# Reordered step schedule of the software-pipelined memory-fusion phase, with two PE ring waits restated

A Trainium2 kernel in raw Bass, reviewed for correctness before it was run.

## The reference

~~~python
import numpy as np
import jax
import jax.numpy as jnp
def _softmax(x, axis=-1):
    return jax.nn.softmax(x, axis=axis)
def _gelu(x):
    return jax.nn.gelu(x, approximate=True)
def _silu(x):
    return jax.nn.silu(x)
def _sigmoid(x):
    return jax.nn.sigmoid(x)
def _layernorm(x, axis=-1, eps=1e-05):
    m = jnp.mean(x, axis=axis, keepdims=True)
    v = jnp.var(x, axis=axis, keepdims=True)
    return (x - m) / jnp.sqrt(v + eps)
def _scatter_add(tgt, idx, src, axis=0):
    return tgt.at[idx].add(src)
def _segment_sum(src, seg, n):
    return jax.ops.segment_sum(src, seg, n)
kernel_name = 'mk_xattn_seq_d2_seqx_r8_a9d9ee'
def setup_inputs(seed: int=0):
    np.random.seed(seed)
    _w = jnp.asarray
    def _rec_inputs():
        import jax
        import jax.numpy as jnp
        _rk = jax.random.key(seed)
        x = 7.22e-05 + 1 * jax.random.normal(jax.random.fold_in(_rk, 1), (8, 256, 256), jnp.float32)
        _lenS = 256 - jax.random.randint(jax.random.fold_in(_rk, 7), (8,), 0, max(1, 256 // 4) + 1, jnp.int32)
        _lenS2 = 1601 - jax.random.randint(jax.random.fold_in(_rk, 8), (8,), 0, max(1, 1601 // 4) + 1, jnp.int32)
        _ctx_1024P = jax.random.normal(jax.random.fold_in(_rk, 11), (8, 16, 128), jnp.float32)
        _ctx_1024c = jax.random.dirichlet(jax.random.fold_in(_rk, 511), 0.3 * jnp.ones((16,), jnp.float32), (8, 1601))
        _ctx_1024t = jnp.einsum('bsk,bkd->bsd', _ctx_1024c, _ctx_1024P)
        _ctx_1024t = _ctx_1024t * jax.lax.rsqrt(jnp.mean(jnp.square(_ctx_1024t)) + 1e-12) * 0.953939
        ctx_1024 = -0.000514642 + 1.00011 * (_ctx_1024t + 0.3 * jax.random.normal(jax.random.fold_in(_rk, 611), (8, 1601, 128), jnp.float32))
        pos_1xS = jnp.broadcast_to(jnp.arange(256, dtype=jnp.int32), (1, 256))
        _validS = jnp.arange(256)[None, :] < _lenS[:, None]
        _validS2 = jnp.arange(1601)[None, :] < _lenS2[:, None]
        _causal = jnp.tril(jnp.ones((256, 256), dtype=bool))
        mask_BxS_ik0 = jnp.where(jnp.broadcast_to(_validS[:, :], (8, 256)), 0, 1).astype(jnp.int32)
        return (x, ctx_1024, pos_1xS, mask_BxS_ik0)
    x, ctx_1024, pos_1xS, mask_BxS_ik0 = _rec_inputs()
    def _L0_xattn_setup():
        import jax, jax.numpy as jnp
        import numpy as np
        H = 256
        NH = 16
        HD = H // NH
        CH = 128
        CC = 128
        CHD = CC // NH
        I = 688
        B = 2
        L = 256
        LE = 128
        EPS = 1e-06
        def rms_norm(x, w):
            xf = x.astype(jnp.float32)
            var = jnp.mean(xf * xf, axis=-1, keepdims=True)
            return (w * (xf * jax.lax.rsqrt(var + EPS))).astype(x.dtype)
        def expert_mask(tt):
            vm = jnp.zeros(tt.shape, dtype=bool)
            vm = vm.at[:, :-1].set((tt[:, :-1] == 1) & (tt[:, 1:] == 1))
            return vm
        def rotate_half(x):
            d = x.shape[-1] // 2
            return jnp.concatenate([-x[..., d:], x[..., :d]], axis=-1)
        def apply_rotary(q, k, position_ids, seq_len):
            inv = 1.0 / 10000.0 ** (jnp.arange(0, HD, 2, dtype=jnp.float32) / HD)
            t = jnp.arange(seq_len, dtype=jnp.float32)
            freqs = jnp.outer(t, inv)
            emb = jnp.concatenate([freqs, freqs], axis=-1)
            cos = jnp.cos(emb)[position_ids][:, None].astype(q.dtype)
            sin = jnp.sin(emb)[position_ids][:, None].astype(q.dtype)
            return (q * cos + rotate_half(q) * sin, k * cos + rotate_half(k) * sin)
        def sdpa(q, k, v, causal):
            scale = 1.0 / np.sqrt(q.shape[-1])
            scores = jnp.einsum('bhqd,bhkd->bhqk', q * scale, k)
            if causal:
                mask = jnp.tril(jnp.ones((q.shape[-2], k.shape[-2]), dtype=bool))
                scores = jnp.where(mask, scores, jnp.finfo(jnp.float32).min)
            p = jax.nn.softmax(scores.astype(jnp.float32), axis=-1).astype(q.dtype)
            return jnp.einsum('bhqk,bhkd->bhqd', p, v)
        def heads(x, nh, hd):
            b, l, _ = x.shape
            return x.reshape(b, l, nh, hd).transpose(0, 2, 1, 3)
        key = jax.random.key(seed)
        ks = jax.random.split(key, 20)
        s = 0.02
        f32 = jnp.float32
        return {'hidden_states': jax.random.normal(ks[0], (B, L, H), f32), 'encoder_outputs': jax.random.normal(ks[1], (B, LE, CH), f32), 'token_type_ids': jax.random.randint(ks[2], (B, L), 0, 2, jnp.int32), 'position_ids': jnp.arange(L, dtype=jnp.int32)[None, :], 'ln_in_w': jnp.ones((H,), f32), 'ln_post_attn_w': jnp.ones((H,), f32), 'ln_post_cross_w': jnp.ones((H,), f32), 'v_qkv': jax.random.normal(ks[3], (H, 3 * H), f32) * s, 'l_qkv': jax.random.normal(ks[4], (H, 3 * H), f32) * s, 'v_dense': jax.random.normal(ks[5], (H, H), f32) * s, 'l_dense': jax.random.normal(ks[6], (H, H), f32) * s, 'cq_w': jax.random.normal(ks[7], (H, CC), f32) * s, 'ckv_w': jax.random.normal(ks[8], (CH, 2 * CC), f32) * s, 'cdense_w': jax.random.normal(ks[9], (CC, H), f32) * s, 'v_gate': jax.random.normal(ks[10], (H, I), f32) * s, 'v_up': jax.random.normal(ks[11], (H, I), f32) * s, 'v_down': jax.random.normal(ks[12], (I, H), f32) * s, 'l_gate': jax.random.normal(ks[13], (H, I), f32) * s, 'l_up': jax.random.normal(ks[14], (H, I), f32) * s, 'l_down': jax.random.normal(ks[15], (I, H), f32) * s}
    _L0_xattn_all = _L0_xattn_setup()
    _L0_xattn_in = {k: v for k, v in _L0_xattn_all.items() if k in ('ln_in_w', 'ln_post_attn_w', 'ln_post_cross_w', 'v_qkv', 'l_qkv', 'v_dense', 'l_dense', 'cq_w', 'ckv_w', 'cdense_w', 'v_gate', 'v_up', 'v_down', 'l_gate', 'l_up', 'l_down')}
    del _L0_xattn_all
    def _L1_xattn_setup():
        import jax, jax.numpy as jnp
        import numpy as np
        EPS = 1e-06
        def _rmsnorm(x, w):
            var = jnp.mean(jnp.square(x), axis=-1, keepdims=True)
            return x * jax.lax.rsqrt(var + EPS) * w
        key = jax.random.key(seed)
        ks = jax.random.split(key, 6)
        B, N, M = (4, 512, 256)
        d_model, memory_dim = (256, 128)
        hidden_states = jax.random.normal(ks[0], (B, N, d_model), dtype=jnp.float32)
        memory = jax.random.normal(ks[1], (B, M, memory_dim), dtype=jnp.float32)
        W_mem = jax.random.normal(ks[2], (d_model, memory_dim), dtype=jnp.float32) / np.sqrt(memory_dim)
        W_gate = jax.random.normal(ks[3], (d_model, 2 * d_model), dtype=jnp.float32) / np.sqrt(2 * d_model)
        b_gate = jax.random.normal(ks[4], (d_model,), dtype=jnp.float32) * 0.01
        norm_w = jnp.ones((d_model,), dtype=jnp.float32)
        return {'hidden_states': hidden_states, 'memory': memory, 'W_mem': W_mem, 'W_gate': W_gate, 'b_gate': b_gate, 'norm_w': norm_w}
    _L1_xattn_all = _L1_xattn_setup()
    _L1_xattn_in = {k: v for k, v in _L1_xattn_all.items() if k in ('W_mem', 'W_gate', 'b_gate', 'norm_w')}
    del _L1_xattn_all
    return {'x': x, 'ctx_1024': ctx_1024, 'pos_1xS': pos_1xS, 'mask_BxS_ik0': mask_BxS_ik0, 'L0_xattn_ln_in_w': _L0_xattn_in['ln_in_w'], 'L0_xattn_ln_post_attn_w': _L0_xattn_in['ln_post_attn_w'], 'L0_xattn_ln_post_cross_w': _L0_xattn_in['ln_post_cross_w'], 'L0_xattn_v_qkv': _L0_xattn_in['v_qkv'], 'L0_xattn_l_qkv': _L0_xattn_in['l_qkv'], 'L0_xattn_v_dense': _L0_xattn_in['v_dense'], 'L0_xattn_l_dense': _L0_xattn_in['l_dense'], 'L0_xattn_cq_w': _L0_xattn_in['cq_w'], 'L0_xattn_ckv_w': _L0_xattn_in['ckv_w'], 'L0_xattn_cdense_w': _L0_xattn_in['cdense_w'], 'L0_xattn_v_gate': _L0_xattn_in['v_gate'], 'L0_xattn_v_up': _L0_xattn_in['v_up'], 'L0_xattn_v_down': _L0_xattn_in['v_down'], 'L0_xattn_l_gate': _L0_xattn_in['l_gate'], 'L0_xattn_l_up': _L0_xattn_in['l_up'], 'L0_xattn_l_down': _L0_xattn_in['l_down'], 'L1_xattn_W_mem': _L1_xattn_in['W_mem'], 'L1_xattn_W_gate': _L1_xattn_in['W_gate'], 'L1_xattn_b_gate': _L1_xattn_in['b_gate'], 'L1_xattn_norm_w': _L1_xattn_in['norm_w']}
def reference(x, ctx_1024, pos_1xS, mask_BxS_ik0, L0_xattn_ln_in_w, L0_xattn_ln_post_attn_w, L0_xattn_ln_post_cross_w, L0_xattn_v_qkv, L0_xattn_l_qkv, L0_xattn_v_dense, L0_xattn_l_dense, L0_xattn_cq_w, L0_xattn_ckv_w, L0_xattn_cdense_w, L0_xattn_v_gate, L0_xattn_v_up, L0_xattn_v_down, L0_xattn_l_gate, L0_xattn_l_up, L0_xattn_l_down, L1_xattn_W_mem, L1_xattn_W_gate, L1_xattn_b_gate, L1_xattn_norm_w):
    import jax
    import jax.numpy as jnp
    def _L0_xattn_ref(hidden_states, encoder_outputs, token_type_ids, position_ids, ln_in_w, ln_post_attn_w, ln_post_cross_w, v_qkv, l_qkv, v_dense, l_dense, cq_w, ckv_w, cdense_w, v_gate, v_up, v_down, l_gate, l_up, l_down):
        import jax, jax.numpy as jnp
        import numpy as np
        H = 256
        NH = 16
        HD = H // NH
        CH = 128
        CC = 128
        CHD = CC // NH
        I = 688
        B = 2
        L = 256
        LE = 128
        EPS = 1e-06
        def rms_norm(x, w):
            xf = x.astype(jnp.float32)
            var = jnp.mean(xf * xf, axis=-1, keepdims=True)
            return (w * (xf * jax.lax.rsqrt(var + EPS))).astype(x.dtype)
        def expert_mask(tt):
            vm = jnp.zeros(tt.shape, dtype=bool)
            vm = vm.at[:, :-1].set((tt[:, :-1] == 1) & (tt[:, 1:] == 1))
            return vm
        def rotate_half(x):
            d = x.shape[-1] // 2
            return jnp.concatenate([-x[..., d:], x[..., :d]], axis=-1)
        def apply_rotary(q, k, position_ids, seq_len):
            inv = 1.0 / 10000.0 ** (jnp.arange(0, HD, 2, dtype=jnp.float32) / HD)
            t = jnp.arange(seq_len, dtype=jnp.float32)
            freqs = jnp.outer(t, inv)
            emb = jnp.concatenate([freqs, freqs], axis=-1)
            cos = jnp.cos(emb)[position_ids][:, None].astype(q.dtype)
            sin = jnp.sin(emb)[position_ids][:, None].astype(q.dtype)
            return (q * cos + rotate_half(q) * sin, k * cos + rotate_half(k) * sin)
        def sdpa(q, k, v, causal):
            scale = 1.0 / np.sqrt(q.shape[-1])
            scores = jnp.einsum('bhqd,bhkd->bhqk', q * scale, k)
            if causal:
                mask = jnp.tril(jnp.ones((q.shape[-2], k.shape[-2]), dtype=bool))
                scores = jnp.where(mask, scores, jnp.finfo(jnp.float32).min)
            p = jax.nn.softmax(scores.astype(jnp.float32), axis=-1).astype(q.dtype)
            return jnp.einsum('bhqk,bhkd->bhqd', p, v)
        def heads(x, nh, hd):
            b, l, _ = x.shape
            return x.reshape(b, l, nh, hd).transpose(0, 2, 1, 3)
        b, l, _ = hidden_states.shape
        vm = expert_mask(token_type_ids)[..., None]
        residual = hidden_states
        x = rms_norm(hidden_states, ln_in_w)
        mixed = jnp.where(vm, x @ v_qkv, x @ l_qkv)
        q, k, v = jnp.split(mixed, 3, axis=-1)
        q, k, v = (heads(q, NH, HD), heads(k, NH, HD), heads(v, NH, HD))
        q, k = apply_rotary(q, k, position_ids, l)
        ctx = sdpa(q, k, v, causal=True)
        ctx = ctx.transpose(0, 2, 1, 3).reshape(b, l, H)
        attn_out = jnp.where(vm, ctx @ v_dense, ctx @ l_dense)
        hidden_states = residual + attn_out
        ci = rms_norm(hidden_states, ln_post_cross_w)
        cq = heads(ci @ cq_w, NH, CHD)
        ckv = encoder_outputs @ ckv_w
        ck, cv = jnp.split(ckv, 2, axis=-1)
        ck, cv = (heads(ck, NH, CHD), heads(cv, NH, CHD))
        cctx = sdpa(cq, ck, cv, causal=False)
        cctx = cctx.transpose(0, 2, 1, 3).reshape(b, l, CC)
        hidden_states = hidden_states + cctx @ cdense_w
        mi = rms_norm(hidden_states, ln_post_attn_w)
        v_out = jax.nn.silu(mi @ v_gate) * (mi @ v_up) @ v_down
        l_out = jax.nn.silu(mi @ l_gate) * (mi @ l_up) @ l_down
        hidden_states = hidden_states + jnp.where(vm, v_out, l_out)
        return hidden_states
    def _L1_xattn_ref(hidden_states, memory, W_mem, W_gate, b_gate, norm_w):
        import jax, jax.numpy as jnp
        import numpy as np
        EPS = 1e-06
        def _rmsnorm(x, w):
            var = jnp.mean(jnp.square(x), axis=-1, keepdims=True)
            return x * jax.lax.rsqrt(var + EPS) * w
        D = hidden_states.shape[-1]
        memory_proj = jnp.einsum('bme,de->bmd', memory, W_mem)
        scores = jnp.einsum('bnd,bmd->bnm', hidden_states, memory_proj) / jnp.sqrt(jnp.float32(D))
        attn = jax.nn.softmax(scores, axis=-1)
        memory_context = jnp.einsum('bnm,bmd->bnd', attn, memory_proj)
        gate_input = jnp.concatenate([hidden_states, memory_context], axis=-1)
        gate = jax.nn.sigmoid(jnp.einsum('bnf,df->bnd', gate_input, W_gate) + b_gate)
        fused = hidden_states + gate * memory_context
        return _rmsnorm(fused, norm_w)
    x = _L0_xattn_ref(x, ctx_1024, mask_BxS_ik0, pos_1xS, L0_xattn_ln_in_w, L0_xattn_ln_post_attn_w, L0_xattn_ln_post_cross_w, L0_xattn_v_qkv, L0_xattn_l_qkv, L0_xattn_v_dense, L0_xattn_l_dense, L0_xattn_cq_w, L0_xattn_ckv_w, L0_xattn_cdense_w, L0_xattn_v_gate, L0_xattn_v_up, L0_xattn_v_down, L0_xattn_l_gate, L0_xattn_l_up, L0_xattn_l_down)
    x = _L1_xattn_ref(x, ctx_1024, L1_xattn_W_mem, L1_xattn_W_gate, L1_xattn_b_gate, L1_xattn_norm_w)
    return x
_drawn_inputs = setup_inputs
def setup_inputs(seed=0):
    import zlib
    import numpy as np
    out = dict(_drawn_inputs(seed))
    spreads = {'L0_xattn_ln_in_w': (1.0, 0.6),
     'L0_xattn_ln_post_attn_w': (1.0, 0.6),
     'L0_xattn_ln_post_cross_w': (1.0, 0.6),
     'L1_xattn_norm_w': (1.0, 0.2)}
    factors = {'L0_xattn_v_qkv': 8.0,
     'L0_xattn_l_qkv': 3.588,
     'L0_xattn_v_dense': 8.0,
     'L0_xattn_l_dense': 3.66,
     'L0_xattn_cq_w': 64.0,
     'L0_xattn_v_gate': 5.334,
     'L0_xattn_v_up': 5.25,
     'L0_xattn_v_down': 5.265,
     'L1_xattn_b_gate': 64.0,
     'L0_xattn_ckv_w': 3.067,
     'L0_xattn_cdense_w': 3.096}
    for name, (base, spread) in spreads.items():
        noise = np.random.default_rng([zlib.crc32(name.encode()), seed]).standard_normal(out[name].shape)
        drawn = base * np.exp(spread * noise) if base else spread * noise
        out[name] = jnp.asarray(drawn.astype(out[name].dtype))
    for name, factor in factors.items():
        out[name] = (out[name] * factor).astype(out[name].dtype)
    return out
~~~

## The kernel before

This version passed the check below.

Parts that the change does not touch are left out, as marked.

~~~python
from collections import namedtuple
from contextlib import ExitStack
import numpy as np
import concourse.bass as bass
from concourse import mybir
ALU = mybir.AluOpType
ACT = mybir.ActivationFunctionType
F32 = mybir.dt.float32
F32R = mybir.dt.float32r
BF16 = mybir.dt.bfloat16
I32 = mybir.dt.int32
AX_X = mybir.AxisListType.X
P = 128
B, L, H = 8, 256, 256
LE, CH = 1601, 128
NH = 16
HD, CHD = H // NH, CH // NH
FF = 688
EPS = 1e-6
T = L // P
C = H // P
KT = (LE + P - 1) // P
LAST = LE - (KT - 1) * P
NJ = (KT + 3) // 4
EVEN = LAST + LAST % 2
MASKED = -(2.0 ** 120)
# ... lines 27 to 33 left out
NCONST = CM0 + 2 * P
# ... lines 35 to 65 left out
def allocator(nc, ctx):
    def sb(name, shape, dt=F32):
        return ctx.enter_context(nc.sbuf_tensor(name, shape, dt))
    def ps(name, shape, dt=F32):
        return ctx.enter_context(nc.psum_tensor(name, shape, dt))
    return sb, ps
def semaphores(nc, ctx, *names):
    return namedtuple("Semaphores", names)(*[ctx.enter_context(nc.semaphore(name)) for name in names])
# ... lines 74 to 81 left out
MAXIMA = [(0, 4 * i, 4) for i in range(4)] + [(1, 2 * i, 2) for i in range(8)]
def plan1(ahead, front, attend):
    out, slots = [], 0
    def put(what, k=0, slot=True):
# ... lines 86 to 142 left out
def self_attention(nc, g, io):
    with ExitStack() as ctx:
# ... lines 145 to 193 left out
        Q_ROWS, K_ROWS = 24 * 16, 12 * 16
# ... lines 195 to 421 left out
        def _(pe):
# ... lines 423 to 444 left out
            def one(g2, f, b, parts, slot0, bank0):
                for what, k, slot in PLAN1[parts][0]:
# ... lines 447 to 494 left out
                    elif what == "scores":
# ... lines 496 to 501 left out
                        scores(b, k)
                    elif what == "context":
                        if k == 0:
                            pe.wait_ge(m.v_ready, 2 * b.number + 2)
                        pe.wait_ge(m.exp_done, 8 * b.number + (4 * k + 4))
                        if k:
                            pe.wait_ge(m.ctx_ready, 2 * b.number + k)
                        context(b, k)
                    elif what == "out":
                        if k == 0:
# ... lines 512 to 517 left out
                        product(dst, terms).then_inc(m.work_ready, 1)
            def scores(b, i):
                for k in range(2):
                    h = 2 * i + k
                    for kt in range(2):
                        a = 256 * kt
                        nc.tensor.matmul(st[:, i % 2, k, a:a + 256 - 128 * kt], ks[b.parity][:, h // 2, kt * P:(kt + 1) * P],
                                         qm[b.parity][:, h, kt * P:L], start=True, stop=False, skip_group_check=True)
                        last = nc.tensor.matmul(st[:, i % 2, k, a:a + P], ident16[:, :], causal[:, P:2 * P],
                                                start=False, stop=True, skip_group_check=True)
                last.then_inc(m.st_ready, 1)
            def context(b, c):
                for what in range(2):
                    for kt in range(2):
# ... lines 532 to 540 left out
QUADS = NH // 4
ITEMS = 26
CHUNKS = 13
FRONT = 14
QC = NJ - 1
HOLD, LATE = 4, 2
def plan(front, maxima, probs):
    out, slots = [], 0
    def put(what, k, slot=True):
# ... lines 550 to 556 left out
    for s in range(steps):
        if probs:
            put("scores", s, False)
            if s == LATE:
                put("lastcol", QUADS - 1)
        if maxima:
            while done < (s + 1) * (items - hold) // steps:
                put("max", done)
                done += 1
                if done % ITEMS == 0 and done < items:
                    put("maxrow", done // ITEMS - 1, False)
                if done % ITEMS == 6 and done > ITEMS:
                    put("maxcol", done // ITEMS - 1)
        if front and s == 2:
            put("norm", 0, False)
        if front:
            while fronts < FRONT and s >= 3 * fronts + 4:
                put("front", fronts)
                fronts += 1
        if probs and s >= 2:
            put("values", s - 2, False)
    if probs:
        put("values", steps - 2, False)
        put("values", steps - 1, False)
    rest = items - done if maxima else 0
    def some(n):
        nonlocal done, rest
        for _ in range(min(n, rest)):
            put("max", done)
            done += 1
            rest -= 1
# ... lines 588 to 596 left out
    if maxima:
        put("maxrow", QUADS - 1, False)
    return out, slots
PLAN = {k: plan(*k) for k in ((1, 0, 0), (1, 1, 0), (1, 1, 1), (0, 1, 1), (0, 0, 1))}
# ... lines 601 to 618 left out
def cross_attention(nc, g, io):
    with ExitStack() as ctx:
# ... lines 621 to 648 left out
        va = [sb(f"v_cross_{s}", [P, KT, NH // 2, 2, 18]) for s in range(2)]
        mp = sb("max_parts2", [P, T, NH, NJ])
        mx = sb("max2", [P, T, NH])
        mn = sb("neg_max2", [P, T, P], F32R)
# ... lines 653 to 669 left out
        NS = QUADS * CHUNKS
        DMA = 16
# ... lines 672 to 674 left out
        def item(k):
            pair, r = divmod(k, ITEMS // 2)
            if r == ITEMS // 2 - 1:
                return pair // 2, 2 * pair, None, NJ - 1
            return pair // 2, 2 * pair + r // (T * QC), (r // QC) % T, r % QC
        def front_part(k):
            return ("x", 0) if k == 0 else ("q", 0) if k == 1 else (("t", "k", "v")[(k - 2) % 3], (k - 2) // 3)
        def slot_of(parts, what, k):
            return next(s for w, n, s in PLAN[parts][0] if (w, n) == (what, k))
        block = ctx.enter_context(nc.Block())
        @block.sync
        def _(sp):
# ... lines 687 to 692 left out
            def one(f, n, b, parts, slot0, bank0):
# ... lines 694 to 698 left out
                load_encoder(i)
                sp.wait_ge(m.work_free, slot0 + (slot_of(parts, "front", 1) + 4))
                if parts != (1, 0, 0):
                    sp.wait_ge(m.qm_ready, 4 * i)
                for blk, part in enumerate((qh, qh, ql)):
                    for quad in range(QUADS):
                        sp.dma_start(qb[32 * blk:32 * blk + 32, quad, :].bitcast(F32),
                                     part[32 * quad:32 * quad + 32, :].bitcast(F32)).then_inc(m.qb_ready, DMA)
                sp.wait_ge(m.work_free, slot0 + (slot_of(parts, "front", FRONT - 2) + 4))
                for quad in range(QUADS):
                    if parts[2]:
# ... lines 710 to 723 left out
        def _(pool):
# ... lines 725 to 732 left out
            def one(f, n, b, parts, slot0, bank0):
# ... lines 734 to 739 left out
                for what, k, slot in PLAN[parts][0]:
                    if what == "max" and k == 0:
                        pool.wait_ge(m.work_ready, slot0 + (slot + 1))
                        pool.wait_ge(m.work_free, slot0 + (slot + 3))
# ... lines 744 to 750 left out
                    elif what in ("maxcol", "lastcol"):
# ... lines 752 to 761 left out
                        pool.wait_ge(m.mrow_ready, 4 * of.number + (k + 1))
                    elif what == "front" and k == FRONT - 1 and not parts[2]:
                        for quad in range(QUADS):
                            mask_quad(f, b, parts, quad)
                        masked = QUADS
                    elif what == "scores" and parts[0] and k >= CHUNKS and k % CHUNKS == 2:
                        mask_quad(f, b, parts, k // CHUNKS - 1)
                        masked += 1
# ... lines 770 to 781 left out
        def _(act):
# ... lines 783 to 785 left out
            def one(f, n, b, parts, slot0, bank0):
# ... lines 787 to 790 left out
                for what, k, slot in PLAN[parts][0]:
                    if what == "scores":
                        act.wait_ge(m.st_ready, NS * b.number + (k + 1))
                        act.wait_ge(m.pv_done, NS * b.number + (k + 1))
# ... lines 795 to 797 left out
                    elif what == "values" and k % CHUNKS == CHUNKS - 1:
# ... lines 799 to 801 left out
                        nc.scalar.activation(accs[:, k // CHUNKS, :, :], acc[:, :, :], ACT.Copy).then_inc(m.acc_copied, 1)
                    elif what == "front":
                        front(f, parts, *front_part(k), work[:, (bank0 + slot) % 3, :], slot0 + (slot + 1))
                    elif what == "sums" and k == 1:
                        act.wait_ge(m.work_free, slot0 + (slot + 4))
                        nc.scalar.activation(cxh[:, :], cx[:, :], ACT.Copy).then_inc(m.cxh_ready, 1)
            def front(f, parts, kind, j, src, ready):
                if kind == "v":
                    return
# ... lines 811 to 828 left out
        def _(dve):
# ... lines 830 to 845 left out
            def one(f, n, b, parts, slot0, bank0):
                for what, k, slot in PLAN[parts][0]:
# ... lines 848 to 852 left out
                    if slot is not None:
                        src = work[:, (bank0 + slot) % 3, :]
                    if what == "max":
                        quad, h, t, j = item(k)
                        dve.wait_ge(m.work_ready, slot0 + (slot + 1))
# ... lines 858 to 865 left out
                    elif what in ("maxcol", "lastcol"):
# ... lines 867 to 870 left out
                        nc.vector.tensor_copy(mt[96:128, :], src[96:128, 0:L]).then_inc(m.work_free, 1)
                    elif what == "front":
                        front(f, n, parts, *front_part(k), src, slot0 + (slot + 1))
                    elif what == "sums" and k == 0:
                        dve.wait_ge(m.work_ready, slot0 + (slot + 1))
# ... lines 876 to 889 left out
            def row_maxima(n, quad, slot0, last_slot):
# ... lines 891 to 897 left out
                nc.vector.scalar_tensor_tensor(mn[:, :, 112 + 4 * quad:116 + 4 * quad], mx[:, :, hs], -1.0,
                                               mn[:, :, 96 + 4 * quad:100 + 4 * quad].bitcast(F32), ALU.mult,
                                               ALU.subtract).then_inc(m.ml_ready, 1)
            def front(f, n, parts, kind, j, src, ready):
                w = chunk_cols(j)
                if kind == "x":
# ... lines 904 to 927 left out
        def _(pe):
# ... lines 929 to 934 left out
            def one(f, n, b, parts, slot0, bank0):
                for what, k, slot in PLAN[parts][0]:
                    if slot is not None:
                        dst = work[:, (bank0 + slot) % 3, :]
                        if what not in ("sums", "out", "maxcol", "lastcol") and what != "front":
                            pe.wait_ge(m.work_free, slot0 + (slot + 1))
                    if what == "max":
                        maxima(n, k, dst)
                    elif what in ("maxcol", "lastcol"):
# ... lines 944 to 947 left out
                        last.then_inc(m.work_ready, 1)
                    elif what == "front":
                        before = slot_of(parts, "front", k - 1) if k else 0
                        front(f, *front_part(k), dst, slot0 + (slot + 1), slot0 + max(slot + 1, before + 4))
                    elif what == "scores":
                        scores(b, k)
                    elif what == "values":
                        values(b, k)
# ... lines 956 to 977 left out
            def maxima(n, k, dst):
# ... lines 979 to 991 left out
                last.then_inc(m.work_ready, 1)
            def scores(b, k):
                quad, h, j = chunk(k)
                if k % CHUNKS == 0:
# ... lines 996 to 1002 left out
            def values(b, k):
# ... lines 1004 to 1016 left out
                last.then_inc(m.pv_done, 1)
            def front(f, kind, j, dst, free, lo_ready):
                i = f.number
                tiles = chunk_tiles(j)
# ... lines 1021 to 1057 left out
FT = 6
FW = (FF + FT - 1) // FT
RING3 = 5
SLOTS3 = FT + 2 + T
def mlp(nc, g, io):
    with ExitStack() as ctx:
# ... lines 1064 to 1089 left out
        FIRST = 2
# ... lines 1091 to 1093 left out
        def iterations(eng, one):
            with eng.Fori(0, B - 1) as b:
                one(b, True)
            one(B - 1, False)
        def slot(b, n):
            return SLOTS3 * b + (FIRST + n)
# ... lines 1100 to 1102 left out
        def _(sp):
            sp.dma_start(lnw[:, :], io["L0_xattn_ln_post_attn_w"].rearrange("(c p) -> p c", p=P),
                         allow_slow_non_contiguous=True).then_inc(m.ln_loaded, 16)
            for e, x in enumerate("vl"):
                for u, name in enumerate(("gate", "up")):
                    sp.dma_start(raw_gu[:, e, u], io[f"L0_xattn_{x}_{name}"].rearrange("(c p) n -> p c n", p=P)).then_inc(m.gu_loaded, 16)
            for e, x in enumerate("vl"):
# ... lines 1110 to 1226 left out
        def _(pe):
# ... lines 1228 to 1235 left out
                    last.then_inc(m.work_ready, 1)
            def one(b, ahead):
                pe.wait_ge(m.xl_ready, 2 * b + 2)
                for i in range(FT):
                    w = width(i)
                    pe.wait_ge(m.work_free, slot(b, i) + 1)
                    if i == 0:
                        pe.wait_ge(m.work_free, SLOTS3 * b + RING3)
                    for u in range(2):
                        terms = []
                        for e in range(2):
                            for c in range(C):
                                terms += three(((gu_hi[:, e, u, c, FW * i:FW * i + w], gu_lo[:, e, u, c, FW * i:FW * i + w]),
                                                (xh[:, e, c, :], xl[:, e, c, :])))
                        for k, (stat, mv) in enumerate(terms):
                            last = nc.tensor.matmul(work[0:w, (FIRST + i) % RING3, u * L:(u + 1) * L], stat, mv,
                                                    start=(k == 0), stop=(k == len(terms) - 1))
                    last.then_inc(m.work_ready, 1)
                if ahead:
                    inputs(b + 1, slot(b, FT), FIRST + FT)
                pe.wait_ge(m.al_ready, FT * b + FT)
                for t in range(T):
                    n = out_slot(t, ahead)
                    pe.wait_ge(m.work_free, slot(b, n) + 1)
                    terms = []
                    for i in range(FT):
                        w = width(i)
                        for stat, mv in three(((ah[0:w, i, t * P:(t + 1) * P], al[0:w, i, t * P:(t + 1) * P]),
                                               (d_hi[0:w, i, :], d_lo[0:w, i, :]))):
                            terms.append((stat, mv))
                    for k, (stat, mv) in enumerate(terms):
                        last = nc.tensor.matmul(work[:, (FIRST + n) % RING3, :], stat, mv, start=(k == 0), stop=(k == len(terms) - 1))
                    last.then_inc(m.work_ready, 1)
            pe.wait_ge(m.xe_ready, 4)
            inputs(0, 0, 0)
            pe.wait_ge(m.gu_lo_ready, 2)
            pe.wait_ge(m.d_lo_ready, 2)
            iterations(pe, one)
RING4 = 4
def plan4(front, attend, close):
    out, slots = [], 0
    def put(what, k=0, slot=True):
        nonlocal slots
        out.append((what, k, slots if slot else None))
        slots += slot
    if attend:
        put("scores", 0, False)
    if close:
        put("fuse", 0, False)
    if front:
        for c in range(C):
            put("x", c)
        put("query", 0)
    if attend:
        put("scores", 1, False)
        for t in range(T):
            put("gate", t)
        for j in range(NJ):
            put("turn", j)
    if close:
        put("finish", 0, False)
    if front:
        for j in range(NJ):
            put("memory", j)
    if attend:
        for j in range(NJ, 2 * NJ):
            put("turn", j)
        put("context", 0)
        for t in range(T):
            put("out", t)
    return out, slots
PLAN4 = {k: plan4(*k) for k in ((1, 0, 0), (1, 1, 0), (1, 1, 1), (0, 1, 1), (0, 0, 1))}
def iterations4(eng, one):
    first = 0
    def run(i, s, before, parts, slot0, bank0):
        one(Batch(i + 1, 1 - s, before + s), Batch(i, s, before), Batch(i - 1, 1 - s, before + s - 1), parts, slot0, bank0)
    run(-1, 1, -1, (1, 0, 0), 0, 0)
    first += PLAN4[1, 0, 0][1]
    run(0, 0, 0, (1, 1, 0), first, first % RING4)
    first += PLAN4[1, 1, 0][1]
    per = PLAN4[1, 1, 1][1]
    assert per % RING4 == 0
    with eng.Fori(0, B // 2 - 1) as pair:
        for s in range(2):
            run(2 * pair + (1 + s), 1 - s, pair + s, (1, 1, 1), (2 * per) * pair + (first + per * s), first % RING4)
    first += per * (B - 2)
    run(B - 1, 1, B // 2 - 1, (0, 1, 1), first, first % RING4)
    first += PLAN4[0, 1, 1][1]
    run(B, 0, B // 2, (0, 0, 1), first, first % RING4)
def fusion(nc, g, io):
    with ExitStack() as ctx:
        sb, ps = allocator(nc, ctx)
        work = ps("work4", [P, RING4, 512])
        st = ps("scores4", [P, NJ * 512])
        raw_m = sb("w_mem", [P, C, CH])
        m_hi = sb("w_mem_hi", [P, C, CH], F32R)
        m_lo = sb("w_mem_lo", [P, C, CH], F32R)
        raw_g = sb("w_gate", [P, C, 2 * H])
        gt = sb("w_gate_t", [P, 4, H])
        g_hi = sb("w_gate_t_hi", [P, C, H], F32R)
        g_lo = sb("w_gate_t_lo", [P, C, H], F32R)
        mc = sb("w_context", [P, 2 * H])
        mc_hi = sb("w_context_hi", [P, 2 * H], F32R)
        mc_lo = sb("w_context_lo", [P, 2 * H], F32R)
        bg = sb("b_gate", [P, H])
        nw = sb("norm_w", [P, H])
        xc = sb("x_of_batch", [P, T, H])
        enc = [sb(f"memory_{s}", [P, KT, CH]) for s in range(2)]
        xh = [sb(f"xt_hi4_{s}", [P, C, L], F32R) for s in range(2)]
        xl = [sb(f"xt_lo4_{s}", [P, C, L], F32R) for s in range(2)]
        qh = [sb(f"queries_hi_{s}", [P, L], F32R) for s in range(2)]
        ql = [sb(f"queries_lo_{s}", [P, L], F32R) for s in range(2)]
        eh = sb("memory_t_hi", [P, LE + 1], F32R)
        el = sb("memory_t_lo", [P, LE + 1], F32R)
        mp = sb("max_parts4", [P, T, NJ])
        mx = sb("max4", [P, T])
        nm = sb("neg_max4", [P, T])
        pr = sb("probs4", [P, T, LE])
        sums = sb("prob_sum_parts4", [P, T, NJ])
        total = sb("prob_sums4", [P, T])
        rt = sb("reciprocal_sums4", [P, T])
# ... lines 1357 to 1377 left out
        block = ctx.enter_context(nc.Block())
        def slot_of(parts, what, k):
            return next(s for w, n, s in PLAN4[parts][0] if (w, n) == (what, k))
        @block.sync
# ... lines 1382 to 1405 left out
        def _(pool):
            def one(f, n, b, parts, slot0, bank0):
                for what, k, slot in PLAN4[parts][0]:
                    if what == "x" and k == 0:
                        if parts[1]:
                            pool.wait_ge(m.xh_ready, 2 * f.number)
                        nc.gpsimd.tensor_copy(xc[:, :, :], g.x[:, bass.ds(2 * f.number, 2), :]).then_inc(m.xc_ready, 1)
                    elif what == "finish":
                        pool.wait_ge(m.ssq_ready, 2 * b.number + 2)
                        nc.gpsimd.tensor_tensor(var[:, :], ssq[:, :], g.eps[:, :], ALU.add).then_inc(m.eps_added, 1)
# ... lines 1416 to 1419 left out
        def _(act):
            def one(f, n, b, parts, slot0, bank0):
                for what, k, slot in PLAN4[parts][0]:
                    if slot is not None:
                        src = work[:, (bank0 + slot) % RING4, :]
                    if what == "scores":
                        act.wait_ge(m.nm_ready, 2 * n.number + (k + 1))
                        for j in range(NJ):
                            js = slice(512 * j, 512 * j + chunk_cols(j))
                            nc.scalar.activation(pr[:, k, js], st[:, js], ACT.Exp, bias=nm[:, k:k + 1], scale=H ** -0.5,
# ... lines 1430 to 1433 left out
                    elif what == "query":
                        act.wait_ge(m.work_ready, slot0 + (slot + 1))
                        nc.scalar.activation(qh[f.parity][:, :], src[:, 0:L], ACT.Copy).then_inc(m.qh_ready, 1)
                    elif what == "memory":
                        act.wait_ge(m.work_ready, slot0 + (slot + 1))
                        w = chunk_cols(k)
                        nc.scalar.activation(eh[:, 512 * k:512 * k + w], src[:, 0:w], ACT.Copy).then_inc(m.eh_ready, 1)
                    elif what == "context":
                        act.wait_ge(m.work_ready, slot0 + (slot + 1))
                        nc.scalar.activation(tth[:, :], src[:, 0:L], ACT.Copy).then_inc(m.tth_ready, 1)
                    elif what == "fuse":
                        act.wait_ge(m.work_free, slot0 + RING4)
                        for t in range(T):
                            nc.scalar.activation(th[:, t, :], gs[b.parity][:, t, :], ACT.Tanh, scale=0.5).then_inc(m.th_ready, 1)
                    elif what == "finish":
                        act.wait_ge(m.fu_ready, 2 * b.number + 2)
                        for t in range(T):
# ... lines 1451 to 1454 left out
        def _(dve):
            dve.sem_inc(m.work_free, RING4)
            for x in (eh, el):
                nc.vector.tensor_copy(x[:, LE:LE + 1], g.zero[:, :]).then_inc(m.pad_ready, 1)
# ... lines 1459 to 1472 left out
            def one(f, n, b, parts, slot0, bank0):
                for what, k, slot in PLAN4[parts][0]:
                    if slot is not None:
                        src = work[:, (bank0 + slot) % RING4, :]
                        if what not in ("x", "query", "memory", "context"):
                            dve.wait_ge(m.work_ready, slot0 + (slot + 1))
                    if what == "scores":
                        for j in range(NJ):
                            dve.wait_ge(m.st_ready, 2 * NJ * n.number + (NJ * k + j + 1))
                            nc.vector.reduce_max(mp[:, k, j:j + 1], st[:, 512 * j:512 * j + chunk_cols(j)],
                                                 AX_X).then_inc(m.mp_ready, 1)
                        dve.wait_ge(m.mp_ready, 2 * NJ * n.number + NJ * (k + 1))
                        nc.vector.reduce_max(mx[:, k:k + 1], mp[:, k, :], AX_X).then_inc(m.mx_ready, 1)
                        dve.wait_ge(m.mx_ready, 2 * n.number + (k + 1))
# ... lines 1487 to 1491 left out
                    elif what == "query":
                        dve.wait_ge(m.qh_ready, f.number + 1)
                        nc.vector.tensor_tensor(ql[f.parity][:, :], src[:, 0:L], qh[f.parity][:, :].bitcast(F32),
                                                ALU.subtract).then_inc(m.work_free, 1)
                    elif what == "memory":
                        w = chunk_cols(k)
                        dve.wait_ge(m.eh_ready, NJ * f.number + (k + 1))
                        nc.vector.tensor_tensor(el[:, 512 * k:512 * k + w], src[:, 0:w], eh[:, 512 * k:512 * k + w].bitcast(F32),
                                                ALU.subtract).then_inc(m.work_free, 1)
                    elif what == "turn":
                        t, j = divmod(k, NJ)
                        tiles = chunk_tiles(j)
                        rows = tile_rows(tiles[-1])
                        nc.vector.tensor_copy(pt[0:rows, tiles[0]:tiles[-1] + 1, t * P:(t + 1) * P],
                                              src[0:rows, 0:len(tiles) * P].rearrange("p (k q) -> p k q", q=P)).then_inc(m.work_free, 1)
                    elif what == "context":
                        dve.wait_ge(m.exp_done, 2 * NJ * n.number + 2 * NJ)
                        nc.vector.reduce_sum(total[:, :], sums[:, :, :], AX_X).then_inc(m.total_ready, 1)
                        dve.wait_ge(m.total_ready, n.number + 1)
# ... lines 1511 to 1513 left out
                    elif what == "out":
                        dve.wait_ge(m.rt_ready, n.number + 1)
                        nc.vector.tensor_scalar(cv[n.parity][:, k, :], src[:, 0:H], rt[:, k:k + 1], None, ALU.mult).then_inc(m.cv_ready, 1)
                        dve.wait_ge(m.work_free, slot0 + (slot_of(parts, "gate", k) + 1 + RING4))
                        nc.vector.scalar_tensor_tensor(gs[n.parity][:, k, :], src[:, H:2 * H], rt[:, k:k + 1], gp[:, k, :],
                                                       ALU.mult, ALU.add).then_inc(m.work_free, 1)
                    elif what == "gate":
                        nc.vector.tensor_tensor(gp[:, k, :], src[:, 0:H], bg[:, :], ALU.add).then_inc(m.work_free, 1)
                    elif what == "fuse":
                        dve.wait_ge(m.th_ready, 2 * b.number + 2)
                        for t in range(T):
# ... lines 1525 to 1527 left out
                        for t in range(T):
                            nc.vector.scalar_tensor_tensor(fu[:, t, :], fz[:, t, :], 0.5, g.x[:, 2 * b.number + t, :], ALU.mult,
                                                           ALU.add).then_inc(m.fu_ready, 1)
                    elif what == "finish":
                        dve.wait_ge(m.rstd_ready, b.number + 1)
                        dve.wait_ge(m.y_free, b.number + 1)
# ... lines 1534 to 1536 left out
            iterations4(dve, one)
        @block.tensor
        def _(pe):
            pe.wait_ge(m.w4_loaded, 64)
            for f in range(4):
                for o in range(C):
                    last = nc.tensor.transpose(st[:, f * H + o * P:f * H + o * P + P], raw_g[:, o, f * P:(f + 1) * P], ident)
                last.then_inc(m.gt_psum, 1)
            for c in range(C):
                last = nc.tensor.transpose(st[:, 2 * 512 + c * P:2 * 512 + c * P + P], raw_m[:, c, :], ident)
            last.then_inc(m.m_psum, 1)
            pe.wait_ge(m.gt_ready, 1)
            for c in range(C):
                last = nc.tensor.matmul(st[:, 3 * 512:3 * 512 + H], raw_m[:, c, :], gt[:, C + c, :], start=(c == 0), stop=(c == C - 1))
            last.then_inc(m.m_psum, 1)
            pe.wait_ge(m.w4_lo, 3)
            pe.wait_ge(m.pad_ready, 2)
            def product(dst, terms):
                for i, (stat, mv) in enumerate(terms):
                    last = nc.tensor.matmul(dst, stat, mv, start=(i == 0), stop=(i == len(terms) - 1))
                return last
            def one(f, n, b, parts, slot0, bank0):
                for what, k, slot in PLAN4[parts][0]:
                    if slot is not None:
                        dst = work[:, (bank0 + slot) % RING4, :]
                    if what == "scores":
                        if k == 0:
                            pe.wait_ge(m.work_free, slot0 + before_attend(parts))
                            if parts != (1, 1, 0):
                                pe.wait_ge(m.exp_done, 2 * NJ * n.number)
                        q = slice(k * P, (k + 1) * P)
                        for j in range(NJ):
                            if k:
                                pe.wait_ge(m.exp_done, 2 * NJ * n.number + (j + 1))
                            w = chunk_cols(j) + chunk_cols(j) % 2
                            product(st[:, 512 * j:512 * j + w],
                                           three(((qh[n.parity][:, q], ql[n.parity][:, q]),
                                                  (eh[:, 512 * j:512 * j + w], el[:, 512 * j:512 * j + w])))).then_inc(m.st_ready, 1)
                    elif what == "x":
                        pe.wait_ge(m.xc_ready, f.number + 1)
                        pe.wait_ge(m.work_free, slot0 + (slot + 1))
                        for t in range(T):
                            last = nc.tensor.transpose(dst[:, t * P:(t + 1) * P], xc[:, t, k * P:(k + 1) * P], ident)
                        last.then_inc(m.work_ready, 1)
                    elif what == "query":
                        pe.wait_ge(m.work_free, slot0 + (slot + RING4))
                        terms = []
                        for c in range(C):
                            terms += three(((m_hi[:, c, :], m_lo[:, c, :]), (xh[f.parity][:, c, :], xl[f.parity][:, c, :])))
                        product(dst[:, 0:L], terms).then_inc(m.work_ready, 1)
                    elif what == "memory":
                        if k == 0:
                            pe.wait_ge(enc_loaded[f.parity], 32 * f.before + 32)
                        pe.wait_ge(m.work_free, slot0 + (slot + 1))
                        for a, kt in enumerate(chunk_tiles(k)):
                            rows = tile_rows(kt)
                            last = nc.tensor.transpose(dst[:, a * P:a * P + rows], enc[f.parity][0:rows, kt, :], ident[0:rows, 0:rows])
                        last.then_inc(m.work_ready, 1)
                    elif what == "turn":
                        t, j = divmod(k, NJ)
                        pe.wait_ge(m.exp_done, 2 * NJ * n.number + (k + 1))
                        pe.wait_ge(m.work_free, slot0 + (slot + 1))
                        for a, kt in enumerate(chunk_tiles(j)):
                            rows = tile_rows(kt)
                            last = nc.tensor.transpose(dst[0:rows, a * P:(a + 1) * P], pr[:, t, kt * P:kt * P + rows], ident)
                        last.then_inc(m.work_ready, 1)
                    elif what == "context":
                        pe.wait_ge(m.work_free, slot0 + (slot + RING4))
                        for kt in range(KT):
                            rows = tile_rows(kt)
                            last = nc.tensor.matmul(dst[:, 0:L], enc[n.parity][0:rows, kt, :], pt[0:rows, kt, :],
                                                    start=(kt == 0), stop=(kt == KT - 1))
                        last.then_inc(m.work_ready, 1)
                        pe.wait_ge(m.work_ready, slot0 + (slot + 1))
                        pe.sem_inc(m.enc_free, 2)
                    elif what == "out":
                        q = slice(k * P, (k + 1) * P)
                        pe.wait_ge(m.work_free, slot0 + (slot + (RING4 if k == 0 else 1)))
                        product(dst, three(((tth[:, q], ttl[:, q]), (mc_hi[:, :], mc_lo[:, :])))).then_inc(m.work_ready, 1)
                    elif what == "gate":
                        q = slice(k * P, (k + 1) * P)
                        pe.wait_ge(m.work_free, slot0 + (slot + 1))
                        terms = []
                        for c in range(C):
                            terms += three(((xh[n.parity][:, c, q], xl[n.parity][:, c, q]), (g_hi[:, c, :], g_lo[:, c, :])))
                        product(dst[:, 0:H], terms).then_inc(m.work_ready, 1)
            def before_attend(parts):
                return RING4 if parts == (1, 1, 0) else RING4 - T
            iterations4(pe, one)
def build(nc, io):
    with ExitStack() as ctx:
        sb, _ = allocator(nc, ctx)
        shared = namedtuple("Shared", "const x tok tok_next vm nvm minus_half eps zero one")
        g = shared(
            const=sb("const", [P, NCONST]),
            x=sb("x", [P, B * T, H]),
            tok=sb("tok", [P, B * T], I32),
            tok_next=sb("tok_next", [P, B * T], I32),
            vm=sb("vm", [P, B * T]),
            nvm=sb("nvm", [P, B * T]),
            minus_half=sb("minus_half", [P, T]),
            eps=sb("eps", [P, T]),
            zero=sb("zero", [P, 1]),
            one=sb("one", [P, 1]),
        )
        self_attention(nc, g, io)
        cross_attention(nc, g, io)
        mlp(nc, g, io)
        fusion(nc, g, io)
_INS = ["x", "ctx_1024", "pos_1xS", "mask_BxS_ik0", "L0_xattn_ln_in_w", "L0_xattn_ln_post_attn_w",
        "L0_xattn_ln_post_cross_w", "L0_xattn_v_qkv", "L0_xattn_l_qkv", "L0_xattn_v_dense", "L0_xattn_l_dense",
        "L0_xattn_cq_w", "L0_xattn_ckv_w", "L0_xattn_cdense_w", "L0_xattn_v_gate", "L0_xattn_v_up", "L0_xattn_v_down",
        "L0_xattn_l_gate", "L0_xattn_l_up", "L0_xattn_l_down", "L1_xattn_W_mem", "L1_xattn_W_gate",
        "L1_xattn_b_gate", "L1_xattn_norm_w"]
def kernel(**inputs):
    import concourse.bacc as _bacc
    from concourse.bass_utils import run_bass_kernel_spmd as _run
    nc = _bacc.Bacc("TRN2", target_bir_lowering=False, num_devices=1)
    arrays, io = {}, {}
    for name in _INS:
        a = np.ascontiguousarray(inputs[name])
        arrays[f"in_{name}"] = a
        io[name] = nc.dram_tensor(f"in_{name}", a.shape, mybir.dt.from_np(a.dtype), kind="ExternalInput").ap()
    arrays["in_constants"] = constants()
    io["const"] = nc.dram_tensor("in_constants", (P, NCONST), F32, kind="ExternalInput").ap()
    io["out"] = nc.dram_tensor("out_0", (B, L, H), F32, kind="ExternalOutput").ap()
# ... lines 1663 to 1666 left out
~~~

## The change

The fusion phase runs three batches in flight: the front (transpose, query, memory transposes), the attention, and the closing gate and norm. The change rearranges one step of that pipeline so that PE has independent work (`gate`, the last two `memory` chunks) between dependent pieces such as `x` to `query` and `context` to `out`, and moves `fuse` behind `context` and `finish` to the end of the step. Since `query` and `out` no longer directly follow the slots they depend on, their waits on `work_free` now name those slots through `slot_of`.

~~~diff
--- before.py
+++ after.py
@@ -1277,33 +1277,39 @@
     def put(what, k=0, slot=True):
         nonlocal slots
         out.append((what, k, slots if slot else None))
         slots += slot
-    if attend:
-        put("scores", 0, False)
-    if close:
-        put("fuse", 0, False)
     if front:
         for c in range(C):
             put("x", c)
+    if attend:
+        put("gate", 0)
+    if front:
         put("query", 0)
     if attend:
+        put("scores", 0, False)
+        put("gate", 1)
         put("scores", 1, False)
-        for t in range(T):
-            put("gate", t)
         for j in range(NJ):
             put("turn", j)
-    if close:
-        put("finish", 0, False)
     if front:
-        for j in range(NJ):
+        for j in range(NJ - 2):
             put("memory", j)
     if attend:
         for j in range(NJ, 2 * NJ):
             put("turn", j)
+    if attend:
         put("context", 0)
+    if close:
+        put("fuse", 0, False)
+    if front:
+        for j in range(NJ - 2, NJ):
+            put("memory", j)
+    if attend:
         for t in range(T):
             put("out", t)
+    if close:
+        put("finish", 0, False)
     return out, slots
 PLAN4 = {k: plan4(*k) for k in ((1, 0, 0), (1, 1, 0), (1, 1, 1), (0, 1, 1), (0, 0, 1))}
 def iterations4(eng, one):
     first = 0
@@ -1578,9 +1584,9 @@
                         for t in range(T):
                             last = nc.tensor.transpose(dst[:, t * P:(t + 1) * P], xc[:, t, k * P:(k + 1) * P], ident)
                         last.then_inc(m.work_ready, 1)
                     elif what == "query":
-                        pe.wait_ge(m.work_free, slot0 + (slot + RING4))
+                        pe.wait_ge(m.work_free, slot0 + max(slot + 1, slot_of(parts, "x", 1) + 1 + RING4))
                         terms = []
                         for c in range(C):
                             terms += three(((m_hi[:, c, :], m_lo[:, c, :]), (xh[f.parity][:, c, :], xl[f.parity][:, c, :])))
                         product(dst[:, 0:L], terms).then_inc(m.work_ready, 1)
@@ -1610,9 +1616,9 @@
                         pe.wait_ge(m.work_ready, slot0 + (slot + 1))
                         pe.sem_inc(m.enc_free, 2)
                     elif what == "out":
                         q = slice(k * P, (k + 1) * P)
-                        pe.wait_ge(m.work_free, slot0 + (slot + (RING4 if k == 0 else 1)))
+                        pe.wait_ge(m.work_free, slot0 + max(slot + 1, slot_of(parts, "context", 0) + 1 + RING4))
                         product(dst, three(((tth[:, q], ttl[:, q]), (mc_hi[:, :], mc_lo[:, :])))).then_inc(m.work_ready, 1)
                     elif what == "gate":
                         q = slice(k * P, (k + 1) * P)
                         pe.wait_ge(m.work_free, slot0 + (slot + 1))
~~~

## The check

The check is the build for the chip, then a run in the instruction-level simulator with its race detector on. The run must end, and the outputs must be finite and agree with the reference within bounds. The ways it can end:

A. it passes
B. a data race: two accesses to the same memory (SBUF, PSUM or DRAM) that nothing orders, a PSUM bank conflict among them
C. a semaphore race: a wait that different increments can meet, or an increment or clear that is not ordered with a wait and can change what the wait sees
D. deadlock or hang: instructions wait on each other for ever, whether the build finds the cycle, the simulator stops, or the run times out
E. NaN or inf turns up in an output or on the way
F. wrong values: finite, but they differ from the reference by more than the check allows
G. a read of memory that was never written or still holds another tile's data, or an access out of bounds
H. the build refuses the kernel: no space, an operand or instruction that the hardware rules do not allow, or a check of the builder such as low-precision accumulation
I. the chip stops the program with an error

## The review, before the run

**Slot counts.** NJ = 4, T = C = 2, RING4 = 4.
- The full step (1,1,1) is now x0 0, x1 1, gate0 2, query 3, scores0, gate1 4, scores1, turn0–3 5–8, memory0–1 9–10, turn4–7 11–14, context 15, fuse, memory2–3 16–17, out0–1 18–19, finish.
- Totals are 7, 20, 20, 13 and 0, as before. `assert per % RING4 == 0` holds, and `bank0` equals `slot0 % 4` at 0, 7, 27, 147 and 160.

**The ring.** `work_free` starts at 4 and only DVE raises it, in plan order. `slot + 1` therefore means the bank's last tenant is freed, and `slot + 1 + RING4` means that slot itself is freed.

**Rewritten waits.**
- `query`: max(3+1, 1+1+4) = 6. This covers x0 and x1, so `xh` and `xl` are written, and it also covers the bank. In (1,0,0) it is max(3, 6) = 6, the old value.
- `out`: max(19, 15+1+4) = 20 for out0 and max(20, 20) for out1. Context is freed, so `tth` and `ttl` are complete. In (0,1,1) both are 15.
- Every plan containing `query` has `x`, and every plan containing `out` has `context`, so `slot_of` finds its entry.

**Unchanged waits against the new order.**
- Scores0 waits `slot0 + before_attend(parts)`, which is slot0+2 and covers slots up to slot0−3. The previous step now ends memory2, memory3, out0, out1, so slot0−3 is exactly memory3 and `eh`/`el` are complete. For (1,1,0) it is slot0+4, and memory3 is the last slot before it.
- `context` waits slot0+19, so all turns are freed and `pt` is complete.
- `out` on DVE waits for gate slots 2 and 4, which are long done.
- gate0 needs slot0+3, so the previous out0 is freed. It reads `xh[n.parity]`, which PE ordered in the previous step's `query`.

**Single buffers.**
- `eh`/`el`: they are rewritten only after `work_ready` of a memory slot, which follows scores1 on PE.
- `th`: ACT `fuse` waits `m.work_free, slot0 + RING4`. All previous slots are freed, and DVE's previous `fuse` precedes that step's out slots.
- `fu`, `ssq`, `rstd`: DVE `finish` waits `rstd_ready`, a chain through Pool and ACT. The next `fuse` follows on DVE.
- `gs`, `cv`: `fuse` uses `b.parity` and `out` uses `n.parity`.
- `enc`: memory2–3 read `enc[f.parity]` after `sem_inc(m.enc_free, 2)`, which releases only `enc[n.parity]`.
- `xc`: Pool waits `xh_ready, 2 * f.number`.
- `st` banks keep their `exp_done` waits.

**Deadlock.**
- Scores1 on PE waits for exps that need DVE scores0, which follows only x0, x1, gate0 and `query` in its step on DVE; all are already issued on PE.
- DVE `fuse` waits on ACT `fuse`, whose wait was met earlier.
- Pool's next `x` sits behind `finish`, which is now at the end of the step and needs only `fu_ready` and `ssq_ready` of the same step. That costs latency and closes no cycle.

**Numerics.** The operations, operands and accumulation groups are the same. Work groups and score groups lie in separate banks.

**Least trust.** The left-out sync body deserves the least trust. `finish` now follows `memory` on DVE. If sync, in a fixed order, waited for step i's result before issuing that step's encoder load, then `pe.wait_ge(enc_loaded[f.parity], ...)` would wait on `finish`, which waits on `memory`: a cycle the old order did not have. A load-first or plan-driven sync has no cycle. Load-first is far more natural, because the `enc` buffer is free from the previous step's context and a late load would have stalled the old kernel too.

Chances: A 83%, B 4%, C 2%, D 8%, E 0.5%, F 1%, G 0.5%, H 0.5%, I 0.5%.

Forecast: A

## The result

The version failed with a data race.

~~~text
RaceCondition: Single-core race (core 0)
WRITE(gate_part) without proper synchronization with prior op READ(gate_part) which is DVE instruction #2159, but this WRITE is only synchronized with DVE instructions through #2156.
Prior Instruction I-12169 : DVE TensorScalarPtr wait:S[work_free]>=R[DVE_tmp_12093] out=[dt.float32@gate_in_0_set:[[512, 128], [1, 256]]] in=[dt.float32@work4_set+768:[[2048, 128], [1, 256]], dt.float32@reciprocal_sums4_set:[[2, 128], [1, 1]], dt.float32@gate_part_set:[[512, 128], [1, 256]]] op0=AluOpType.mult reverse0=False op1=AluOpType.add reverse1=False apply_transpose=False is_tensor_scalar_addr=False is_scalar_tensor_tensor=True is_tensor_tensor_scan=False negate_second_output=False  update:S[work_free]++1
Current Instruction I-12184 : DVE TensorTensor wait:S[work_ready]>=148 out=[dt.float32@gate_part_set:[[512, 128], [1, 256]]] in=[dt.float32@work4_set+1536:[[2048, 128], [1, 256]], dt.float32@b_gate_set:[[256, 128], [1, 256]]] op=AluOpType.add  update:S[work_free]++1
~~~

## The repair

A later version passed the same check. Against the failing version:

~~~diff
--- before.py
+++ after.py
@@ -1285,36 +1285,36 @@
         put("gate", 0)
     if front:
         put("query", 0)
     if attend:
         put("scores", 0, False)
         put("gate", 1)
         put("scores", 1, False)
         for j in range(NJ):
             put("turn", j)
+    if close:
+        put("fuse", 0, False)
     if front:
         for j in range(NJ - 2):
             put("memory", j)
     if attend:
         for j in range(NJ, 2 * NJ):
             put("turn", j)
+    if close:
+        put("finish", 0, False)
     if attend:
         put("context", 0)
-    if close:
-        put("fuse", 0, False)
     if front:
         for j in range(NJ - 2, NJ):
             put("memory", j)
     if attend:
         for t in range(T):
             put("out", t)
-    if close:
-        put("finish", 0, False)
     return out, slots
 PLAN4 = {k: plan4(*k) for k in ((1, 0, 0), (1, 1, 0), (1, 1, 1), (0, 1, 1), (0, 0, 1))}
 def iterations4(eng, one):
     first = 0
     def run(i, s, before, parts, slot0, bank0):
         one(Batch(i + 1, 1 - s, before + s), Batch(i, s, before), Batch(i - 1, 1 - s, before + s - 1), parts, slot0, bank0)
     run(-1, 1, -1, (1, 0, 0), 0, 0)
     first += PLAN4[1, 0, 0][1]
     run(0, 0, 0, (1, 1, 0), first, first % RING4)
@@ -1518,18 +1518,20 @@
                         dve.wait_ge(m.tth_ready, n.number + 1)
                         nc.vector.tensor_tensor(ttl[:, :], src[:, 0:L], tth[:, :].bitcast(F32), ALU.subtract).then_inc(m.work_free, 1)
                     elif what == "out":
                         dve.wait_ge(m.rt_ready, n.number + 1)
                         nc.vector.tensor_scalar(cv[n.parity][:, k, :], src[:, 0:H], rt[:, k:k + 1], None, ALU.mult).then_inc(m.cv_ready, 1)
                         dve.wait_ge(m.work_free, slot0 + (slot_of(parts, "gate", k) + 1 + RING4))
                         nc.vector.scalar_tensor_tensor(gs[n.parity][:, k, :], src[:, H:2 * H], rt[:, k:k + 1], gp[:, k, :],
                                                        ALU.mult, ALU.add).then_inc(m.work_free, 1)
                     elif what == "gate":
+                        if k == 0:
+                            dve.wait_ge(m.work_free, slot0 + RING4)
                         nc.vector.tensor_tensor(gp[:, k, :], src[:, 0:H], bg[:, :], ALU.add).then_inc(m.work_free, 1)
                     elif what == "fuse":
                         dve.wait_ge(m.th_ready, 2 * b.number + 2)
                         for t in range(T):
                             nc.vector.scalar_tensor_tensor(fz[:, t, :], th[:, t, :], 1.0, cv[b.parity][:, t, :], ALU.add,
                                                            ALU.mult).then_inc(m.fz_ready, 1)
                         dve.wait_ge(m.fz_ready, 2 * b.number + 2)
                         for t in range(T):
                             nc.vector.scalar_tensor_tensor(fu[:, t, :], fz[:, t, :], 0.5, g.x[:, 2 * b.number + t, :], ALU.mult,
~~~

## Which parts matter

Each of these was run through the same check:

- only the part of the repair at lines 1294 to 1294 (from `if front:`) of the failing version: failed with a data race ("RaceCondition: Single-core race (core 0) / READ(tanh4) without proper synchronization with prior op WRITE(tanh4) which is Activation instruction #888, but this READ is only synchronized with Activation instructions through #887. / Prior Instruction I-11641 : ACT Activation wait:S[work_free]>=R[Activation_tmp_11601] out=[dt.float32@tanh4_set:[[512, 128], [1, 256]]] in=[dt.float32@gate_in_0_set:[[512, 128], [1, 256]], 0, 0.5, 0] func=ActivationFunctionType.Tanh  update:S[th_ready]++1")
- only the part of the repair at lines 1300 to 1303 (from `if attend:`) of the failing version: deadlocked ("DeadlockException: Deadlock detected! / simulate(): machine quiescent with 22 timeline(s) still parked — deadlock: /   core 0 I-11509: parked on SemWait { wait: SyncWait { sync_type: semaphore, id: 238, ant_name: Some("ssq_ready"), wait_mode: sem_ge_reg, wait_value: None, wait_reg: Some("Pool_tmp_11506") }, receive_overhead_ns: 35 }")
- only the part of the repair at lines 1310 to 1311 (from `if close:`) of the failing version: deadlocked ("DeadlockException: Deadlock detected! / simulate(): machine quiescent with 7 timeline(s) still parked — deadlock: /   core 0 I-11655: parked on SemWait { wait: SyncWait { sync_type: semaphore, id: 223, ant_name: Some("work_ready"), wait_mode: sem_ge_reg, wait_value: None, wait_reg: Some("Activation_tmp_11652") }, receive_overhead_ns: 8 }")
- only the part of the repair at lines 1527 to 1527 (from `nc.vector.tensor_tensor(gp[:, k, :], src[:, 0:H], bg[:, :], ALU.add).t`) of the failing version: passed the check

## Why

**The fault.** The reads and writes at stake are on `gp` (`gate_part`), which is single-buffered across batches. DVE reads `gp[:, k, :]` in `out` and overwrites it in the next step's `gate`. Both instructions are on DVE, and the check still demands a semaphore that proves the read is complete.

**Placing the message.** The writer waits for `work_ready` >= 148 and reads `work4` at offset 1536, which is bank 3. DVE waits `slot0 + (slot + 1)`, so `slot0 + slot` is 147. The plan totals give first slots 7 + 20 + 6 * 20 = 147 for the plan (0,1,1). That plan has no front, so its `put("gate", 0)` takes slot 0. The writer is therefore gate0 of the last batch.

The earlier reader uses `work4` offset 768, which is bank 1, columns H to 2H, with `rt` and `gp` at k = 0. That is out0 of the last full step: first slot 127, slot 18, absolute slot 145, bank 1.

**What orders them.** DVE has only the `work_ready` wait, so the order must come through PE. PE `gate` waits `slot0 + (slot + 1)` = 148. `work_free` starts at 4, so 148 proves 144 frees, slots 0 to 143. Slot 143 is memory2.

From there the DVE order is memory2, memory3, out0's `tensor_scalar`, out0's `scalar_tensor_tensor`. If the last is #2159, memory2 is #2156, exactly the limit in the message.

DVE's `finish` lies between the two steps, but its `rstd_ready` wait, as far as the printed lines show, traces back to `fu_ready` from `fuse`, which precedes memory2. The printed waits of `finish` do not cover out0.

In a full step gate0 is slot 2 and its wait is `slot0 + 3`, which covers slots up to `slot0 - 2`, the previous out0. Only the plan without a front is short. The old order put scores0 before both gates. There DVE waits on its own `mp_ready`, which covers everything earlier on DVE. The change moved gate0 ahead of that wait. gate1 still follows scores0.

**The repair.** The `gate` addition alone passed:
`dve.wait_ge(m.work_free, slot0 + RING4)` at k == 0. In the last attend step it is 151, so 147 frees, slots 0 to 146, both previous `out` slots. The `work_free` increment is attached to the very instruction that reads `gp`, so the wait orders the write after that read. This is a cure, not a silencing. It cannot deadlock DVE, since all those increments come earlier in DVE's own order.

The moves of `fuse` and `finish` are unrelated to the race. Applied singly they are not even complete edits:
- The part at 1294 adds a second `fuse`. Its DVE wait `2 * b.number + 2` is already met by the first, so nothing orders its read of `th` after ACT's second write. That is the `tanh4` race.
- The part at 1300 removes `fuse` and doubles `finish`. Pool's `finish` waits for `ssq_ready`. ACT's `finish` waits for `fu_ready`, whose only printed increment stands in `fuse`, now in no plan.
- The part at 1310 leaves no `finish` at all. It deadlocked. The closing chain cannot run, but the left-out sync and other bodies are needed to say how that reaches the parked ACT wait.

The three moves together without the new wait were not run. By reading, out0, out1 and the next gate0 keep their order and counts, so the race would remain.

The evidence does not settle why the later version moved `fuse` and `finish`.

## On a chip

Harm on a chip is unlikely but not shown either way. The Trainium skill's page "VectorE: DVE Perf Modes" describes a pipeline drain between DVE ops and measures stale data only for a read after a write with nothing between; here a write follows a read, with out1's two instructions and `finish`'s two in between. No run on a chip is shown.

## The review in hindsight

The step that went wrong is "gate0 needs slot0+3, so the previous out0 is freed." It took gate0's slot from the plan (1,1,1), where `x` fills slots 0 and 1. In (0,1,1) there is no front, gate0 is slot 0, and the same wait is only `slot0 + 1`, covering slots up to `slot0 - 4`, which is memory2. The review had the total of 13 for that plan and checked `out` in it, so the slot table was one step away.

`gp` is also missing from its list of single buffers, although `out` reads it and `gate` rewrites it one step later. Asking what, in the old order, separated those two on DVE would have led to the `mp_ready` wait in scores0, which gate0 had just been moved past.

The ring arithmetic for `query`, `out` and scores0 was right. The least-trusted place, a cycle through sync, was not the fault.

## What to carry to other kernels

When a step is moved in a plan built from optional parts, redo the slot and wait counts for every variant, above all the first and last ones where a part is missing. A ring wait proves only what its number covers, and the same expression can cover a buffer's last reader in one variant and miss it in another. A reorder can also carry an instruction past a wait that silently ordered it, and this check can ask for that order even between two instructions of one engine, as here on DVE.
